# A change to a kernel

A Trainium2 kernel in Tile. Each change is traced through the code before it is run; then its result is given, and at the end why.

## The inputs

From the reference program:

~~~python
kernel_name = 'mk_prb_d2_jaxref_r8_89f004'
~~~

The reference program's inputs, by name, type and shape:

~~~text
L0_attn_x: float32 [2, 1024, 128]
L0_attn_bv_q: float32 [16, 8]
L0_attn_bv_k: float32 [16, 8]
L0_attn_bv_v: float32 [16, 8]
L0_ffn_gw: float32 [128, 32]
L0_ffn_gb: float32 [32]
L0_ffn_w1: float32 [32, 128, 64]
L0_ffn_b1: float32 [32, 64]
L0_ffn_w3: float32 [32, 128, 64]
L0_ffn_b3: float32 [32, 64]
L0_ffn_w2: float32 [32, 64, 128]
L0_ffn_b2: float32 [32, 128]
L0_ffn_sw1: float32 [128, 128]
L0_ffn_sb1: float32 [128]
L0_ffn_sw3: float32 [128, 128]
L0_ffn_sb3: float32 [128]
L0_ffn_sw2: float32 [128, 128]
L0_ffn_sb2: float32 [128]
L1_attn_pos_emb_k: float32 [256, 8]
L1_attn_Wq: float32 [128, 128]
L1_attn_Wk: float32 [128, 128]
L1_attn_Wv: float32 [128, 128]
L1_attn_Wproj: float32 [128, 128]
L1_ffn_gate_w: float32 [16, 128]
L1_ffn_gate_bias: float32 [16]
L1_ffn_gate_proj: float32 [16, 176, 128]
L1_ffn_up_proj: float32 [16, 176, 128]
L1_ffn_down_proj: float32 [16, 128, 176]
L1_ffn_shared_gate_w: float32 [352, 128]
L1_ffn_shared_up_w: float32 [352, 128]
L1_ffn_shared_down_w: float32 [128, 352]
~~~

## The kernel

This version passes the check below. Parts that the changes do not touch are left out, as marked.

~~~python
import math
from contextlib import ExitStack
from functools import partial
import concourse.bass as bass
import concourse.tile as tile
from concourse import mybir
# ... lines 7 to 12 stand in the diff
PSUM = bass.MemoryType.PSUM
DRAM = bass.MemoryType.DRAM
P = 128
D = 128
B = 2
T = 1024
NT = T // P
TB = 512
NB = T // TB
H = 16
HD = D // H
NS = 4
NG = 4
EPS = 1e-5
BIG = 3.0e38
E0, I0, K0, G0, KG0 = 32, 64, 4, 8, 4
E1, I1, K1, G1, KG1 = 16, 176, 4, 4, 2
M0 = E0 * I0 // P
SH1 = 2 * I1
I1H = I1 // 2
WX = 4 * I1H + 2 * D
NBLK = (B * T * K1 + E1 * (P - 1)) // P
NTT = B * NT
NBLK0 = -(-((T * K0 + E0 * (P - 1)) // P) // 4) * 4
NQ0 = NBLK0 // 4
# ... lines 38 to 41 left out
def fused_layers_kernel(ctx: ExitStack, tc: tile.TileContext, a: dict, out: bass.AP):
    nc = tc.nc
    const = ctx.enter_context(tc.tile_pool(name="const", bufs=1))
    l1w = ctx.enter_context(tc.tile_pool(name="w1pool", bufs=1, side="right"))
    moe_pool = tc.tile_pool(name="moe", bufs=2, side="right")
    moe = moe_pool.__enter__()
    dram = ctx.enter_context(tc.tile_pool(name="dram", bufs=1, space=DRAM))
    psum = {}
    def psum_pools(n_big, n_acc, n_ffn, n_sm):
        held = ExitStack()
        for name, n in (("big", n_big), ("acc", n_acc), ("ffn", n_ffn), ("sm", n_sm)):
            if n:
                psum[name] = held.enter_context(tc.tile_pool(name=f"ps_{name}{n_sm}", bufs=n, space=PSUM))
        return held
    def big():
        return psum["big"].tile([P, 2, TB], F32, tag="big", name="big")
    def acc():
        return psum["acc"].tile([P, TB], F32, tag="acc", name="acc")
    def small():
        if "sm" not in psum:
            return big()[:, 0, :]
        return psum["sm"].tile([P, TB], F32, tag="sm", name="sm")
    def quads(t):
        return t.rearrange("p (i c) -> p i c", c=P)
    banks = psum_pools(3, 1, 1, 0)
    early = ctx.enter_context(tc.tile_pool(name="early", bufs=1))
    l0_pool = tc.tile_pool(name="l0", bufs=1)
    l0 = l0_pool.__enter__()
    def load(pool, name, shape, src=None):
        t = pool.tile(shape, F32, tag=name, name=name, bufs=1)
        nc.sync.dma_start(t, a[name] if src is None else src)
        return t
    def load_row(pool, name, n):
        return load(pool, name, [P, n], a[name].partition_broadcast(P))
    xs = [l0.tile([P, NT, D], F32, tag=f"x{b}", name=f"x{b}") for b in range(B)]
    for b, q in ((0, 0), (0, 1), (1, None)):
        t = slice(0, NT) if q is None else slice(4 * q, 4 * q + 4)
        nc.sync.dma_start(xs[b][:, t, :], a["x"][b].rearrange("(i p) d -> p i d", p=P)[:, t, :])
    bvq = load(const, "bv_q", [P, 1])
    bvk = load(const, "bv_k", [P, 1])
# ... lines 82 to 92 stand in the diff
    sw3 = load(l0, "sw3", [P, D])
    sb3 = load(l0, "sb3", [P, 1])
    sw2 = load(l0, "sw2", [P, D])
    sb2 = load(l0, "sb2", [P, 1])
    gate_w = load(l1w, "gate_w", [P, E1])
    gate_b = load_row(l1w, "gate_b", E1)
    sgw = load(moe, "sgw", [P, SH1])
    suw = load(moe, "suw", [P, SH1])
    sdw = moe.tile([P, 3, D], F32, tag="sdw", name="sdw", bufs=1)
    nc.sync.dma_start(sdw[:, 0:2, :], a["sdw"][0:256, :].rearrange("(m p) d -> p m d", p=P))
    nc.sync.dma_start(sdw[0:SH1 - 256, 2, :], a["sdw"][256:SH1, :])
    wq = load(const, "wq", [P, D])
    wk = load(const, "wk", [P, D])
    wv = load(const, "wv", [P, D])
    wp = load(const, "wp", [P, D])
    pos = const.tile([P, 2 * RAD], F32, tag="pos", name="pos")
    for m in range(H):
        nc.sync.dma_start(pos[m * HD:(m + 1) * HD, :], a["posT"])
    ident = const.tile([P, P], F32, tag="ident", name="ident")
    make_identity(nc, ident)
    mask = const.tile([P, NS], F32, tag="mask", name="mask")
    nc.vector.tensor_reduce(
        mask, ident.rearrange("p (r s d) -> p s r d", r=NG, s=NS), AX.XY, ALU.add
    )
    def sign(src, name):
        pos_ = const.tile([P, 1], F32, tag=name + "p", name=name + "p")
        neg_ = const.tile([P, 1], F32, tag=name + "n", name=name + "n")
        sg = const.tile([P, 1], F32, tag=name + "s", name=name + "s")
        nc.vector.tensor_scalar(pos_, src, 0.0, None, ALU.is_gt)
        nc.vector.tensor_scalar(neg_, src, 0.0, None, ALU.is_lt)
        nc.vector.tensor_sub(sg, pos_, neg_)
        return sg
    sq, sk, sv = sign(bvq, "sq"), sign(bvk, "sk"), sign(bvv, "sv")
    sqk = const.tile([P, 1], F32, tag="sqk", name="sqk")
    nc.vector.tensor_mul(sqk, sq, sk)
    mqk = const.tile([P, NS], F32, tag="mqk", name="mqk")
    nc.vector.tensor_scalar(mqk, mask, sqk, None, ALU.mult)
    msv = const.tile([P, NS], F32, tag="msv", name="msv")
    nc.vector.tensor_scalar(msv, mask, sv, None, ALU.mult)
    posd = const.tile([P, 2 * RAD], F32, tag="posd", name="posd")
# ... lines 133 to 136 left out
    is_aux = const.tile([P, NS], F32, tag="is_aux", name="is_aux")
    not_aux = const.tile([P, NS], F32, tag="not_aux", name="not_aux")
    pick = const.tile([P, D], F32, tag="pick", name="pick")
    for s in range(NS):
        rows = ident.rearrange("p (r c) -> p r c", r=NG)[:, :, aux[s]:aux[s] + 1]
        nc.vector.tensor_reduce(is_aux[:, s:s + 1], rows, AX.XY, ALU.add)
# ... lines 143 to 146 left out
    nc.vector.tensor_scalar(not_aux, is_aux, -1.0, 1.0, ALU.mult, ALU.add)
    k_add = const.tile([P, 2, NS], F32, tag="k_add", name="k_add")
    for i, col in enumerate((lo_col, hi_col)):
        nc.vector.tensor_scalar(k_add[:, i, :], not_aux, col, None, ALU.mult)
# ... lines 151 to 153 left out
    rev = const.tile([P, E0], F32, tag="rev", name="rev")
# ... lines 155 to 163 left out
    nc.gpsimd.affine_select(out=lower, in_=lower, pattern=[[1, E1], [-1, E1]], compare_op=ALU.is_ge,
                            fill=0.0, base=-1, channel_multiplier=0)
    filled = l1w.tile([P, NTT], F32, tag="filled", name="filled")
    nc.gpsimd.iota(filled, [[P, NTT]], base=0, channel_multiplier=0, allow_small_or_imprecise_dtypes=True)
    block_no = l1w.tile([P, NBLK], F32, tag="block_no", name="block_no")
    nc.gpsimd.iota(block_no, [[1, NBLK]], base=0, channel_multiplier=0, allow_small_or_imprecise_dtypes=True)
    zeros = const.tile([P, D], F32, tag="zeros", name="zeros")
    nc.gpsimd.memset(zeros, 0.0)
    twice = l0.tile([M0, 2], F32, tag="twice", name="twice")
    nc.gpsimd.iota(twice, [[1, 2]], base=0, channel_multiplier=2, allow_small_or_imprecise_dtypes=True)
    def layernorm(x, xn, pool, tiles=range(NT)):
        st = pool.tile([P, NT, 6], F32, tag="ln_st", name="ln_st")
        mv = pool.tile([P, NT, 2], F32, tag="ln_mv", name="ln_mv")
        for i in tiles:
# ... lines 178 to 194 stand in the diff
                ALU.subtract, ALU.mult,
            )
    def transpose_tokens(xn, xT, blocks=range(NB)):
        for q in blocks:
            ps = quads(small())
            for i in range(4):
                t = 4 * q + i
                nc.tensor.transpose(ps[:, i, :], xn[:, t * D:(t + 1) * D], ident)
            dst = quads(xT[:, q * TB:(q + 1) * TB])
            if q % 2:
                nc.scalar.copy(dst, ps)
            else:
                nc.vector.tensor_copy(dst, ps)
    def spread(col, n):
        return col.unsqueeze(2).to_broadcast([P, col.shape[1], n])
    def top_k(work, n_rows, n, k, pool, tag, each=None):
# ... lines 211 to 214 left out
        for j in range(k):
# ... lines 216 to 218 left out
            nc.vector.tensor_tensor(eq, eq, order, ALU.mult)
# ... lines 220 to 230 left out
            if j < k - 1:
                nc.vector.scalar_tensor_tensor(work, one, -BIG, work, ALU.mult, ALU.add)
# ... lines 233 to 264 left out
    def gate_logits(xT, w, n):
        ps = small()[:, 0:NT * n].rearrange("p (t n) -> p t n", n=n)
# ... lines 267 to 269 left out
    def keep_rows(eng, dst, y, rows, first):
        if first:
            eng.tensor_scalar(dst, y, rows, None, ALU.mult)
        else:
            eng.scalar_tensor_tensor(dst, y, rows, dst, ALU.mult, ALU.add)
    units, opened, closed, last_exp = [], [], [0], {}
    later = []
    def ffn_block(parts, xT, tok, yT, bias_mm, out_bias):
        held = {}
        for i, part in enumerate(parts):
            units.append((part, xT, tok, held, i == 0, i == len(parts) - 1, yT, bias_mm, out_bias))
    def open_unit(weigh=nc.gpsimd):
        (m, wa, wb, w2m, ba, bb, rows), xT, tok = units[len(opened)][:3]
        if rows is not None:
            cb = moe.tile([P, TB], F32, tag="cb", name="cb", bufs=3)
            for lo, hi, src in rows:
                nc.sync.dma_start(cb[lo:hi, :], src[tok:tok + TB].partition_broadcast(hi - lo))
        hh = big()
        nc.tensor.matmul(hh[0:m, 0, :], wa, xT, start=True, stop=True)
        nc.tensor.matmul(hh[0:m, 1, :], wb, xT, start=True, stop=True)
        sg = moe.tile([P, TB], F32, tag="sg", name="sg")
        t = moe.tile([P, TB], F32, tag="t", name="t")
        h = moe.tile([P, TB], F32, tag="h", name="h", bufs=4)
# ... lines 293 to 301 stand in the diff
            nc.vector.scalar_tensor_tensor(h[0:m], hh[0:m, 1, :], bb, t[0:m], ALU.add, ALU.mult)
        if rows is not None:
            weigh.tensor_mul(h[0:m], h[0:m], cb[0:m])
        opened.append(h)
    def close_unit():
        (m, _, _, w2m, _, _, _), _, _, held, first, last, yT, bias_mm, out_bias = units[closed[0]]
        h = opened[closed[0]]
        opened[closed[0]] = None
        closed[0] += 1
        if first:
            held["y"] = psum["ffn"].tile([P, TB], F32, tag="ffn", name="ffn")
        y = held["y"]
        nc.tensor.matmul(y, w2m, h[0:m], start=first, stop=last and bias_mm is None)
        if last:
            yT = yT()
            if bias_mm is not None:
                nc.tensor.matmul(y, bias_mm[0], bias_mm[1], start=False, stop=True)
            if out_bias is not None:
                nc.vector.tensor_scalar(yT, y, out_bias, None, ALU.add)
            else:
                nc.scalar.copy(yT, y)
# ... lines 323 to 326 left out
    slots0_x = dram.tile([NBLK0 * P, D], F32, tag="slots0_x", name="slots0_x")
    slots0_y = dram.tile([NBLK0 * P, D], F32, tag="slots0_y", name="slots0_y")
    cw0_rows = dram.tile([E0, T], F32, tag="cw0", name="cw0")
    xn0, xT0, cwT0 = {}, {}, {}
    U32 = mybir.dt.uint32
    def regroup0(i):
        by_row = wx0.rearrange("(e p) w -> p e w", p=P)
        if i < 2:
            nc.sync.dma_start(by_row[:, :, P + i * I0:P + (i + 1) * I0],
                              a[("w1", "w3")[i]].rearrange("p (e w) -> p e w", e=E0))
        else:
            lo, c = ((0, slice(0, P)), (I0, slice(2 * P, 3 * P)))[i - 2]
            nc.sync.dma_start(wx0.rearrange("(e p) w -> e p w", p=P)[:, lo:lo + I0, c],
                              a["w2"].rearrange("(e p) d -> e p d", p=I0))
            nc.sync.dma_start(by_row[I0 - lo:P - lo, :, c], zeros[0:I0].unsqueeze(1).to_broadcast([I0, E0, D]))
# ... lines 342 to 347 left out
    def normed0(b, tiles):
        if b not in xn0:
            xn0[b] = l0.tile([P, T], F32, tag=f"xn{b}", name=f"xn{b}")
        layernorm(xs[b], xn0[b], l0, tiles)
    def turned0(b, blocks):
        if b not in xT0:
            xT0[b] = l0.tile([P, T], F32, tag=f"xT{b}", name=f"xT{b}")
        transpose_tokens(xn0[b], xT0[b], blocks)
    cw_of = {}
    def gate0(b):
        ps = gate_logits(xT0[b], gw, E0)
# ... lines 359 to 361 left out
        nc.vector.tensor_tensor(sc, ps, gb.unsqueeze(1).to_broadcast([P, NT, E0]), ALU.add)
# ... lines 363 to 366 left out
        nc.vector.tensor_reduce(red, sc, AX.X, ALU.add)
        nc.vector.reciprocal(red, red)
        nc.vector.tensor_tensor(sc, sc, spread(red, E0), ALU.mult)
# ... lines 370 to 377 left out
        nc.vector.tensor_scalar(less, keep, -1.0, BIG, ALU.add, ALU.mult)
        wide = [P, NT, G0, E0 // G0]
        s4, w4 = (t.rearrange("p t (g m) -> p t g m", g=G0) for t in (sc, work[:, :, 0:E0]))
        nc.vector.tensor_tensor(w4, s4, keep.unsqueeze(3).to_broadcast(wide), ALU.mult)
        nc.vector.tensor_tensor(w4, w4, less.unsqueeze(3).to_broadcast(wide), ALU.add)
        yield
        if b == 0:
# ... lines 385 to 388 left out
            nc.vector.scalar_tensor_tensor(cw, rest[:, :, 0:E0], GONE, sc, ALU.is_equal, ALU.mult)
# ... lines 390 to 400 left out
            nc.vector.tensor_tensor(chosen0[j], number.unsqueeze(1).to_broadcast([P, NT, E0]),
                                    spread(which[:, :, j], E0), ALU.is_equal)
            if j % 2:
                yield
        nc.vector.tensor_add(some0, chosen0[0], chosen0[1])
        nc.vector.tensor_add(some0, some0, chosen0[2])
        yield
        nc.vector.tensor_add(some0, some0, chosen0[3])
        cw = cw_of[b] = l0.tile([P, NT, E0], F32, tag="cw", name="cw")
        nc.vector.tensor_mul(cw, some0, sc)
    chosen0 = [l0.tile([P, NT, E0], F32, tag=f"chosen0{j}", name=f"chosen0{j}") for j in range(K0)]
    some0 = l0.tile([P, NT, E0], F32, tag="some0", name="some0")
    share0 = moe.tile([P, NT, K0], F32, tag="share0", name="share0", bufs=1)
# ... lines 414 to 426 stand in the diff
        for q in range(NB):
            ps = quads(small())
            for i in range(4):
                nc.tensor.transpose(ps[0:E0, i, :], cw_of[b][:, 4 * q + i, :], ident)
            nc.vector.tensor_copy(quads(cwT0[b][:, q * TB:(q + 1) * TB]), ps[0:E0])
        if b == 0:
            nc.sync.dma_start(cw0_rows, cwT0[b])
    def counted0(b):
        ps = small()
        some = some0.rearrange("p t e -> p (t e)")
        for i, m in enumerate((ahead, ones)):
            nc.tensor.matmul(ps[:, i * NT * E0:(i + 1) * NT * E0], m, some, start=True, stop=True)
        counted[b] = [l0.tile([P, NT, E0], F32, tag=n, name="counted") for n in ("sc", "work")]
        for i, t in enumerate(counted[b]):
            nc.vector.tensor_copy(t.rearrange("p t e -> p (t e)"), ps[:, i * NT * E0:(i + 1) * NT * E0])
    def sort0(b):
        yield
        rank, in_tile = counted[b]
        at = l0.tile([P, NT, E0], F32, tag="rest", name="at0")
# ... lines 446 to 456 left out
        nc.vector.tensor_reduce(n_blk, full, AX.X, ALU.add)
# ... lines 458 to 467 left out
        nc.vector.tensor_scalar(first, first, float(P), None, ALU.mult)
        nc.vector.tensor_tensor(at, at, first.unsqueeze(1).to_broadcast([P, NT, E0]), ALU.add)
        yield
        slot = l0.tile([P, NT, K0], F32, tag="slot0f", name="slot0f")
        for j in range(K0):
            nc.vector.tensor_mul(some0, chosen0[j], at)
            nc.vector.tensor_reduce(slot[:, :, j], some0, AX.X, ALU.add)
            yield
        nc.vector.tensor_copy(slot0, slot)
        row = l0.tile([P, NBLK0], F32, tag="row0f", name="row0f")
        for lo in range(0, NBLK0, NT):
            nc.vector.tensor_tensor(rank, end.unsqueeze(1).to_broadcast([P, NT, E0]),
                                    spread(block_no[:, lo:lo + NT], E0), ALU.is_le)
            nc.vector.tensor_reduce(row[:, lo:lo + NT], rank, AX.X, ALU.add)
            if lo // NT % 2:
                yield
        nc.vector.tensor_scalar(row, row, float(E0 - 1), None, ALU.min)
        nc.vector.tensor_scalar(row0, row[0:1, :], float(P), None, ALU.mult)
        hot[b] = l0.tile([M0, 2, NBLK0], F32, tag="hot", name="hot")
        for i in range(2):
            nc.vector.tensor_scalar(hot[b][:, i, :], row[0:M0, :], twice[:, i:i + 1], None, ALU.is_equal)
    def biased0(b):
        ps = small()
        for m in range(2):
# ... lines 492 to 498 stand in the diff
    scatters0 = []
    def scatter0(b, i):
        t, j = i // K0, i % K0
        d = nc.gpsimd.indirect_dma_start(
            slots0_x[:, :], bass.IndirectOffsetOnAxis(ap=slot0[:, t, j:j + 1], axis=0),
            xn0[b][:, t * D:(t + 1) * D], None
        )
        tc.declare_no_dep(d.ins, group="scatters0", reason="every choice has a slot of its own")
        tc.add_to_no_dep_group("scatters0", d.ins)
        scatters0.append(d.ins.name)
# ... lines 509 to 520 stand in the diff
                mybir.DependencyClass.Sync, mybir.DependencyReason.DATA), reason="any slot")
        for k, row in enumerate(rows):
            nc.sync.dma_start(w[:, k, :], wx0[bass.ds(row, P), k % 2 * P:(k % 2 + 2) * P])
        quad_w[g], quad_x[g] = w, x
    def turn0(g):
        ps = quads(psum["ffn"].tile([P, TB], F32, tag="ffn", name="turn"))
        x = quad_x.pop(g)
        for i in range(4):
            nc.tensor.transpose(ps[:, i, :], x[:, i, :], ident)
        quad_xT[g] = moe.tile([P, 4, P], F32, tag="sg", name="bxT0")
        nc.vector.tensor_copy(quad_xT[g], ps)
    def hidden0(g):
        ps = psum["ffn"].tile([P, TB], F32, tag="ffn", name="hidden").rearrange("p (m j c) -> p m j c", m=2, j=2)
        w, xT = quad_w[g], quad_xT.pop(g)
        for j in range(2):
            for m in range(2):
                for h in range(2):
                    c = (1 - h) * P + m * I0
                    nc.tensor.matmul(ps[I0 * h:I0 * (h + 1), m, j, :], w[:, 2 * j + h, c:c + I0],
                                     xT[:, 2 * j + h, :], start=True, stop=True)
        t = moe.tile([P, 4, P], F32, tag="h", name="bh0", bufs=4)
        sg, quad_h[g] = t[:, 0:2, :], t[:, 2:4, :]
        for j in range(2):
            ba, bb = (bias0[:, m, 2 * g + j:2 * g + j + 1] for m in range(2))
            e = nc.scalar.activation(sg[:, j, :], ps[:, 0, j, :], AF.Sigmoid, bias=ba)
            last_exp["name"] = e.ins.name
            nc.vector.scalar_tensor_tensor(sg[:, j, :], ps[:, 0, j, :], ba, sg[:, j, :], ALU.add, ALU.mult)
            nc.vector.scalar_tensor_tensor(quad_h[g][:, j, :], ps[:, 1, j, :], bb, sg[:, j, :], ALU.add, ALU.mult)
    def outputs0(g):
        ps = small()
# ... lines 551 to 555 left out
        y = moe.tile([P, 4, P], F32, tag="cb", name="by0", bufs=3)
        nc.scalar.copy(y, quads(ps))
        nc.sync.dma_start(slots0_y[4 * g * P:4 * (g + 1) * P, :].rearrange("(i p) d -> p i d", p=P), y)
    fetched0 = {}
    def gather0(b, i):
        t, j = i // K0, i % K0
        y = moe.tile([P, D], F32, tag="got0", name="got0", bufs=6)
        d = nc.gpsimd.indirect_dma_start(
            y, None, slots0_y[:, :], bass.IndirectOffsetOnAxis(ap=slot0[:, t, j:j + 1], axis=0)
        )
        paced(d)
        fetched0[b, i] = y
    def gathered0(b, i):
        t, j = i // K0, i % K0
        x = xs[b][:, t, :]
# ... lines 571 to 577 stand in the diff
        def output(q):
            yT0[b, q] = moe.tile([P, TB], F32, tag="yT", name="yT")
            return yT0[b, q]
        for q in range(NB):
            ffn_block(parts, xT0[b][:, q * TB:(q + 1) * TB], q * TB, partial(output, q),
                      (b2, cwT0[b][:, q * TB:(q + 1) * TB]), sb2)
    attn0, yT0, masked, y_of, at_of = {}, {}, {}, {}, {}
    steps0 = [(b, s, q, kt) for b in range(B) for s in range(NS) for q in range(NB)
              for kt in range(4 * (q + 1))]
    def scores0(i):
        b, s, q, kt = steps0[i]
        if kt == 0:
            if q == 0:
                masked[b, s] = l0.tile([P, T], F32, tag="qm", name="qm", bufs=2)
            c = slice(q * TB, (q + 1) * TB)
            nc.vector.tensor_scalar(masked[b, s][:, c], xT0[b][:, c], mqk[:, s:s + 1], None, ALU.mult)
            if s == q == 0:
                attn0[b] = l0.tile([P, T], F32, tag="attn", name="attn")
        off = max(0, kt * P - q * TB)
        halves = [big(), big()]
        for r in (2, 3, 0, 1):
            g = slice(32 * r, 32 * r + 32)
            nc.tensor.matmul(
                halves[r // 2][:, r % 2, off:TB], xT0[b][g, kt * P:(kt + 1) * P],
                masked[b, s][g, q * TB + off:(q + 1) * TB], start=True, stop=True,
            )
        at = l0.tile([P, NG, TB], F32, tag="at", name="at", bufs=2)
# ... lines 605 to 613 left out
            )
        at_of[i] = at
    def values0(i):
        b, s, q, kt = steps0[i]
        off = max(0, kt * P - q * TB)
        last = 4 * (q + 1) - 1
        if kt == 0:
            y_of[b, s, q] = acc()
        y, at = y_of[b, s, q], at_of.pop(i)
        for r in range(NG):
            nc.tensor.matmul(
                y[32 * r:32 * r + 32, off:TB], xn0[b][:, kt * P + 32 * r:kt * P + 32 * r + 32],
                at[:, r, off:TB], start=(kt == 0), stop=(kt == last),
            )
# ... lines 628 to 639 stand in the diff
            nc.vector.tensor_add(x2s[b][:, 4 * q:4 * q + 4, :], xs[b][:, 4 * q:4 * q + 4, :], ps)
    def normed1(b, tiles=range(NT)):
# ... lines 642 to 650 stand in the diff
        ps = gate_logits(xT1[b], gate_w, E1)
        sc = l1w.tile([P, NT, E1], F32, tag="sc", name="sc1")
        sf = l1w.tile([P, NT, E1], F32, tag="sf", name="sf1")
        red = l1w.tile([P, NT], F32, tag="red", name="red1")
        nc.scalar.activation(sc, ps, AF.Sigmoid)
        nc.vector.tensor_tensor(sf, sc, gate_b.unsqueeze(1).to_broadcast([P, NT, E1]), ALU.add)
        keep = yield from top_groups(sf, E1, G1, KG1, l1w, "g1")
        wide = [P, NT * G1, E1 // G1]
        kw = keep.rearrange("p t g -> p (t g)").unsqueeze(2).to_broadcast(wide)
        s4 = sf.rearrange("p t (g m) -> p (t g) m", g=G1)
        nc.vector.tensor_tensor(s4, s4, kw, ALU.mult)
        mine = slice(b * NT, (b + 1) * NT)
        yield from top_k(sf, NT, E1, K1, l1w, "e1", [t[:, mine, :] for t in chosen])
        for j in range(K1):
            nc.vector.tensor_mul(sf, chosen[j][:, mine, :], sc)
            nc.vector.tensor_reduce(share[:, mine, j], sf, AX.X, ALU.add)
            yield
        nc.vector.tensor_reduce(red, share[:, mine, :], AX.X, ALU.add)
        nc.vector.tensor_scalar(red, red, 1e-20, None, ALU.add)
        nc.vector.reciprocal(red, red)
        nc.vector.tensor_tensor(share[:, mine, :], share[:, mine, :], spread(red, K1), ALU.mult)
    slot_of = l1w.tile([P, NTT, K1], U32, tag="slot_of", name="slot_of")
    weight_row = l1w.tile([1, NBLK], U32, tag="weight_row", name="weight_row")
    def sort1():
        wide = [P, NTT, E1]
        some = l1w.tile(wide, F32, tag="some", name="some")
        at = l1w.tile(wide, F32, tag="at", name="at1")
        count = l1w.tile([P, 4, E1], F32, tag="count", name="count")
        n_tok, n_blk, start_, end_ = (count[:, i, :] for i in range(4))
        slot = l1w.tile([P, NTT, K1], F32, tag="slot", name="slot")
# ... lines 681 to 685 left out
        ps = small()
# ... lines 687 to 699 left out
        nc.vector.tensor_reduce(n_blk, some, AX.X, ALU.add)
        yield
        nc.vector.tensor_tensor(some, lower, n_blk.unsqueeze(1).to_broadcast(by_e), ALU.mult)
        nc.vector.tensor_reduce(start_, some, AX.X, ALU.add)
        nc.vector.tensor_add(end_, start_, n_blk)
        nc.vector.tensor_scalar(start_, start_, float(P), None, ALU.mult)
        yield
        nc.vector.tensor_tensor(at, at, start_.unsqueeze(1).to_broadcast(wide), ALU.add)
        for j in range(K1):
            nc.vector.tensor_mul(some, chosen[j], at)
            nc.vector.tensor_reduce(slot[:, :, j], some, AX.X, ALU.add)
# ... lines 711 to 713 left out
        for lo in range(0, NBLK, NTT):
# ... lines 715 to 718 left out
            nc.vector.tensor_reduce(row[:, lo:lo + n], some[:, 0:n, :], AX.X, ALU.add)
            yield
        nc.vector.tensor_scalar(row, row, float(E1 - 1), float(P), ALU.min, ALU.mult)
# ... lines 722 to 737 left out
    def scatter(i):
        t, j = i // K1, i % K1
        x = xn1[t // NT][:, (t % NT) * D:(t % NT + 1) * D]
# ... lines 741 to 743 left out
        tc.declare_no_dep(d.ins, group="scatters", reason="every choice has a slot of its own")
        tc.add_to_no_dep_group("scatters", d.ins)
        scatters.append(d.ins.name)
# ... lines 747 to 755 left out
    def gathered(i):
        t, j = i // K1, i % K1
        x = x2s[t // NT][:, t % NT, :]
        y = fetched.pop(i)
        nc.gpsimd.tensor_scalar(y, y, share[:, t, j:j + 1], None, ALU.mult)
# ... lines 761 to 763 left out
    def result(b, q):
        (nc.sync if b else nc.gpsimd).dma_start(out[b, q * TB:(q + 1) * TB, :].rearrange("(i p) d -> p i d", p=P),
                          x2s[b][:, 4 * q:4 * q + 4, :])
    held = {}
    block_w, block_x, block_xT, block_h, block_y, first_row = {}, {}, {}, {}, {}, {}
    def fetch_w(i):
        if i >= NBLK:
            return
        if i % 6 < 4:
            t = const.tile([P, T], F32, tag=("xn10", "xn11", "xT10", "xT11")[i % 6], name="blockw")
        else:
            t = held["p"][i % 2][:, 0:T]
        if i % 4 == 0:
            n = min(4, NBLK - i)
            _, rows = nc.values_load_multi_w_load_instructions(
# ... lines 779 to 784 left out
    def fetch_x(g):
# ... lines 786 to 788 left out
        if g < 2:
            t = quads(pools["late"].tile([P, TB], F32, tag=("x0", "yu")[g], name="bx"))
        else:
            t = quads(held["p"][0][:, T + TB * (g % 2):T + TB * (g % 2 + 1)])
# ... lines 793 to 799 left out
    def turn_x(g):
# ... lines 801 to 803 left out
        ps = quads(small())
# ... lines 805 to 807 left out
        t = quads(held["p"][1][:, T + TB * (g % 2):T + TB * (g % 2 + 1)])
        nc.scalar.copy(t[:, 0:n, :], ps[:, 0:n, :])
        block_xT[g] = t
    def hidden(i):
        w, xT = block_w[i], block_xT[i // 4][:, i % 4, :]
        ps = quads(small())[0:I1H]
        for j in range(4):
            nc.tensor.matmul(ps[:, j, :], w[:, j * I1H:(j + 1) * I1H], xT, start=True, stop=True)
        sg = w[0:I1H, WX:WX + 2 * P].rearrange("p (i c) -> p i c", c=P)
        h = pools["late"].tile([P, 2, P], F32, tag="bh", name="bh", bufs=3)[0:I1H]
        nc.scalar.activation(sg, ps[:, 0:2, :], AF.Sigmoid)
        nc.vector.tensor_mul(sg, ps[:, 0:2, :], sg)
        nc.vector.tensor_mul(h, ps[:, 2:4, :], sg)
        block_h[i] = h
    def outputs(i):
        g, n = i // 4, min(4, NBLK - i // 4 * 4)
        if i % 4 == 0:
            block_y[g] = quads(small())
        ps, h, w = block_y[g], block_h.pop(i), block_w.pop(i)
# ... lines 827 to 829 left out
        if i % 4 == n - 1:
            t = quads(pools["late"].tile([P, TB], F32, tag="yu", name="by"))
            nc.scalar.copy(t[:, 0:n, :], ps[:, 0:n, :])
# ... lines 833 to 835 left out
    def experts():
        held["p"] = [pools["late"].tile([P, NG * TB], F32, tag="p", name="room", bufs=2) for _ in range(2)]
# ... lines 838 to 850 left out
    def folded1(b, q):
        ps = quads(small())
        for i in range(4):
            nc.tensor.transpose(ps[:, i, :], yT1[b, q][:, i * P:(i + 1) * P], ident)
        x = x2s[b][:, 4 * q:4 * q + 4, :]
        nc.vector.tensor_add(x, x, ps)
    def blocks1(b, blocks=range(NB)):
        parts = []
        for m in range(3):
            n = min(P, SH1 - m * P)
            parts.append((n, sgw[:, m * P:m * P + n], suw[:, m * P:m * P + n], sdw[0:n, m, :], None, None, None))
        def output(q):
            yT1[b, q] = moe.tile([P, TB], F32, tag="yT", name="yT")
            later.append([2, folded1, (b, q)])
            return yT1[b, q]
        for q in blocks:
            ffn_block(parts, xT1[b][:, q * TB:(q + 1) * TB], None, partial(output, q), None, None)
    groups = [(b, s, q) for b in range(B) for s in range(NS) for q in range(NB)]
    LEAD = 10
    full, head, near, qa, negmax, yacc, probs = {}, {}, {}, {}, {}, {}, {}
    attn = {}
    pools = {}
    N_BOUNCE = 10
# ... lines 874 to 879 stand in the diff
                nc.gpsimd.memset(t, 0.0)
                negmax[s, i] = t
    def bounce_rows(i):
        t = dram.tile([NG, P, W], F32, tag=f"bounce{i}", name=f"bounce{i}")
        for r in range(NG):
            nc.sync.dma_start(t[r, :, 0:P - 1], zeros[:, 0:P - 1])
        bounces.append(t)
    def four_banks():
        if "sm" in psum:
            return [small() for _ in range(NG)]
        pairs = [big(), big()]
        return [pairs[r // 2][:, r % 2, :] for r in range(NG)]
    def rows_of(r):
        return slice(32 * r, 32 * r + 32)
    def projections(b):
        qf = early.tile([P, T], F32, tag="qf", name="qf")
        kf = early.tile([P, T], F32, tag="kf", name="kf")
        v = early.tile([P, NT, D], F32, tag="vf", name="vf")
        for q in range(NB):
            c = slice(q * TB, (q + 1) * TB)
            ps = small()
            nc.tensor.matmul(ps, wq, xT1[b][:, c], start=True, stop=True)
            nc.scalar.mul(qf[:, c], ps, 1.0 / math.sqrt(HD))
            ps = small()
            nc.tensor.matmul(ps, wk, xT1[b][:, c], start=True, stop=True)
            nc.scalar.copy(kf[:, c], ps)
            ps = quads(small())
            for i in range(4):
                t = q * TB + i * P
                nc.tensor.matmul(ps[:, i, :], xT1[b][:, t:t + P], wv, start=True, stop=True)
            nc.scalar.copy(v[:, 4 * q:4 * q + 4, :], ps)
        full[b] = qf, kf, v
    def queries(b, s):
        qs = early.tile([P, T], F32, tag="qs", name="qs", bufs=2)
        nc.vector.tensor_scalar(qs, full[b][0], mask[:, s:s + 1], None, ALU.mult)
        head[b, s] = (qs,)
    def operands(b, s):
        l1 = pools["l1"]
        _, kf, v = full[b]
        ks = []
        for i, name in enumerate(("kls", "khs")):
            t = l1.tile([P, T], F32, tag=name, name=name, bufs=2)
            nc.gpsimd.tensor_scalar(t, kf, not_aux[:, s:s + 1], k_add[:, i, s:s + 1], ALU.mult, ALU.add)
            ks.append(t)
# ... lines 924 to 929 left out
    def by_position(n, pair):
        b, s, q = groups[n]
        qs = head[b, s][0]
        ps = [t.rearrange("p (j w) -> p j w", j=2) for t in four_banks()]
# ... lines 934 to 940 left out
        for r in range(NG):
            nc.scalar.copy(rel[:, :, r, 0:2 * RAD], ps[r])
# ... lines 943 to 961 left out
    def positions(n, pair):
        by_position(n, pair)
# ... lines 964 to 968 left out
    def scan(n, i, half):
        b, s, q = groups[n]
        l1 = pools["l1"]
        qs, kl, kh, _ = head[b, s]
        qt = 4 * q + i
        ps = four_banks()
# ... lines 975 to 990 left out
        for k0, k1, close in pieces:
            slot = len(used)
            used.append(slot)
            for r in range(NG):
                part = ps[r][:, (k0 - lo) * P:(k1 - lo) * P]
                if close:
                    junk = l1.tile([P, NEAR], F32, tag="junk", name="junk")
                    w0 = (k0 - (qt - 1)) * P
                    nc.vector.tensor_tensor_reduce(
                        junk[:, 0:(k1 - k0) * P], part, near[n, i][:, r, w0:w0 + (k1 - k0) * P],
                        1.0, -BIG, ALU.add, ALU.max, mx[:, r, slot:slot + 1],
# ... lines 1002 to 1007 left out
    def augment(n):
        b, s, q = groups[n]
        ps = small()
# ... lines 1011 to 1017 left out
    def scores(n, kt):
        b, s, q = groups[n]
        _, kl, kh, _ = head[b, s]
        ps = [small() for _ in range(NG)]
# ... lines 1022 to 1055 left out
    def unload(n):
        b, s, q = groups[n]
        late = pools["late"]
        if s == q == 0:
            attn[b] = [late.tile([P, T], F32, tag=name, name=name) for name in ("attn1", "sums")]
        yu = late.tile([P, TB], F32, tag="yu", name="yu")
        nc.scalar.copy(yu, yacc[n])
        for dst, rows in zip(attn[b], (mask, is_aux)):
            keep_rows(nc.vector, dst[:, q * TB:(q + 1) * TB], yu, rows[:, s:s + 1], s == 0)
    def finish(b, q):
        y, sums = attn[b]
        for i in range(4):
            c = slice(q * TB + i * P, q * TB + (i + 1) * P)
            ps = small()
            nc.tensor.matmul(ps[:, 0:P], pick, sums[:, c], start=True, stop=True)
            inv = pools["late"].tile([P, P], F32, tag="inv", name="inv", bufs=2)
            nc.vector.reciprocal(inv, ps[:, 0:P])
            nc.vector.tensor_mul(y[:, c], y[:, c], inv)
    def project(b, q):
        y = attn[b][0]
        ps = quads(small())
        for i in range(4):
            c = slice(q * TB + i * P, q * TB + (i + 1) * P)
            nc.tensor.matmul(ps[:, i, :], y[:, c], wp, start=True, stop=True)
        x = x2s[b][:, 4 * q:4 * q + 4, :]
        nc.vector.tensor_add(x, x, ps)
        if b:
            result(b, q)
    begin = {}
    def at_step(t, f, *args):
        begin.setdefault(t, []).append((f, args))
    for n, (b, s, q) in enumerate(groups):
        t0 = 8 * n - LEAD
        if q == 0:
            if s == 0:
                at_step(t0 - 8, projections, b)
            at_step(t0 - 7, queries, b, s)
# ... lines 1093 to 1099 stand in the diff
        extra.setdefault((c, slot), []).append((f, args))
    def one_part(gen):
        next(gen, None)
    MID, END = 1, 2
    FIRST, LAST = range(NT // 2), range(NT // 2, NT)
    def every(c0, gen, per):
        for n in range(20):
            at(c0 + int(n / per), one_part, gen, slot=MID)
    at(0, normed0, 0, FIRST)
    at(0, turned0, 0, (0,))
    at(1, normed0, 0, LAST)
    at(3, turned0, 0, (1,))
    every(4, gate0(0), 1.75)
# ... lines 1113 to 1121 stand in the diff
        at(16 + 3 * i, regroup0, i)
    at(13, normed0, 1, FIRST)
    at(14, normed0, 1, LAST)
    at(15, turned0, 1, (0,), slot=END)
    at(16, turned0, 1, (1,), slot=END)
# ... lines 1127 to 1140 stand in the diff
        at(c - 1, turn0, g, slot=END)
    DONE = QUADS + 3 * (NQ0 - 1) // 2 + 1
    at(DONE, outputs0, NQ0 - 1, slot=END)
# ... lines 1144 to 1155 stand in the diff
        at(30 + N_BOUNCE + i, clear, i)
    for i in range(4):
        at(62 + 4 * i, regroup, i)
# ... lines 1159 to 1194 stand in the diff
    def events(c, slot):
        for f, args in extra.get((c, slot), ()):
            f(*args)
    with tc.manual_schedule(engines={mybir.EngineType.PE}):
        for c in range(max(extra)[0] + 1):
            events(c, 0)
            if c < N_ATT:
                scores0(c)
            events(c, MID)
            if 0 < c <= N_ATT:
                values0(c - 1)
            events(c, END)
            for entry in list(later):
                entry[0] -= 1
# ... lines 1209 to 1211 left out
        for _, f, args in later:
# ... lines 1213 to 1227 left out
    def beside(t, f, *args):
        aside.setdefault(t, []).append((f, args))
    def routing():
        yield from gate1(1)
        yield from sort1()
    route = routing()
    def route_on(last=False):
        for _ in route:
# ... lines 1236 to 1249 left out
    with tc.manual_schedule(engines={mybir.EngineType.PE}):
        near_by(1, 1)
        for t in range(N_STEPS + 1):
# ... lines 1253 to 1256 left out
            for f, args in before:
                if f is not positions:
# ... lines 1259 to 1270 left out
            for f, args in before:
                if f is positions:
# ... lines 1273 to 1289 left out
def kernel(**inputs):
# ... lines 1291 to 1295 left out
    laid = {
# ... lines 1297 to 1302 left out
        "w1": g[f0 + "w1"].transpose(1, 0, 2).reshape(D, E0 * I0),
        "b1": g[f0 + "b1"].reshape(M0, P).T,
        "w3": g[f0 + "w3"].transpose(1, 0, 2).reshape(D, E0 * I0),
        "b3": g[f0 + "b3"].reshape(M0, P).T,
        "w2": g[f0 + "w2"].reshape(E0 * I0, D),
# ... lines 1308 to 1314 left out
        "posT": g["L1_attn_pos_emb_k"].T,
        "wq": g["L1_attn_Wq"].T,
        "wk": g["L1_attn_Wk"].T,
        "wv": g["L1_attn_Wv"].T,
        "wp": g["L1_attn_Wproj"].T,
        "gate_w": g[f1 + "gate_w"].T,
        "gate_b": g[f1 + "gate_bias"],
        "gproj": g[f1 + "gate_proj"].reshape(E1 * I1, D).T,
        "uproj": g[f1 + "up_proj"].reshape(E1 * I1, D).T,
        "dproj": g[f1 + "down_proj"].transpose(0, 2, 1).reshape(E1 * I1, D),
        "sgw": g[f1 + "shared_gate_w"].T,
        "suw": g[f1 + "shared_up_w"].T,
        "sdw": g[f1 + "shared_down_w"].T,
# ... lines 1328 to 1336 left out
    out = nc.dram_tensor("out_0_dram", (B, T, D), F32, kind="ExternalOutput").ap()
# ... lines 1338 to 1341 left out
~~~

## The check

Each version is built for the chip and then run in the instruction-level simulator with its race detector on. The run must end, and the outputs must be finite and agree with the reference within bounds. A version can fail by a data race, a semaphore race, a deadlock, NaN or inf, wrong values, a read of memory that it has not written, or a refusal by the build. The simulator fills memory that was never written with NaN and refuses most reads of bytes that still belong to an earlier tile. Tile gives a tile its slot at its first write; tiles of one tag take their slots in the order in which the code first writes them, while other ready work may be reordered; a deadlock over slots is found when the kernel is built.

## Change 1, to the kernel above

~~~diff
--- before.py
+++ after.py
@@ -7,6 +7,7 @@
 from concourse.masks import make_identity
 from concourse._compat import with_exitstack
 F32 = mybir.dt.float32
+I32 = mybir.dt.int32
 AF = mybir.ActivationFunctionType
 ALU = mybir.AluOpType
 AX = mybir.AxisListType
@@ -82,11 +83,12 @@
     bvv = load(const, "bv_v", [P, 1])
     gw = load(l0, "gw", [P, E0])
     gb = load_row(l0, "gb", E0)
-    w1 = load(l0, "w1", [P, E0 * I0])
-    w3 = load(l0, "w3", [P, E0 * I0])
+    w1, w3 = ([load(l0, f"{n}{i}", [P, E0 * I0 // 2], a[n][:, i * E0 * I0 // 2:(i + 1) * E0 * I0 // 2])
+               for i in range(2)] for n in ("w1", "w3"))
     b1 = load(l0, "b1", [P, M0])
     b3 = load(l0, "b3", [P, M0])
-    w2 = load(l0, "w2", [P, M0, D], a["w2"].rearrange("(m p) d -> p m d", p=P))
+    w2 = [load(l0, f"w2{i}", [P, M0 // 2, D], a["w2"].rearrange("(m p) d -> p m d", p=P)[:, i * M0 // 2:(i + 1) * M0 // 2])
+          for i in range(2)]
     b2 = load(l0, "b2", [E0, D])
     sw1 = load(l0, "sw1", [P, D])
     sb1 = load(l0, "sb1", [P, 1])
@@ -178,17 +180,18 @@
             nc.vector.bn_stats(st[:, i, :], x[:, i, :])
             nc.vector.bn_aggr(mv[:, i, :], st[:, i, :])
         var = pool.tile([P, NT], F32, tag="ln_var", name="ln_var")
-        root = pool.tile([P, NT], F32, tag="ln_root", name="ln_root")
         t = pool.tile([P, NT], F32, tag="ln_t", name="ln_t")
         rstd = pool.tile([P, NT], F32, tag="ln_rstd", name="ln_rstd")
         c = slice(tiles[0], tiles[-1] + 1)
         nc.vector.tensor_scalar(var[:, c], mv[:, c, 1], EPS, None, ALU.add)
-        nc.scalar.activation(root[:, c], var[:, c], AF.Sqrt)
-        nc.vector.reciprocal(t[:, c], root[:, c])
-        nc.vector.tensor_mul(t[:, c], t[:, c], var[:, c])
-        nc.vector.tensor_add(t[:, c], t[:, c], root[:, c])
-        nc.vector.tensor_scalar(t[:, c], t[:, c], 0.5, None, ALU.mult)
-        nc.vector.reciprocal(rstd[:, c], t[:, c])
+        bits = t.bitcast(I32)[:, c]
+        nc.vector.tensor_scalar(bits, var.bitcast(I32)[:, c], 1, None, ALU.arith_shift_right)
+        nc.vector.tensor_scalar(rstd.bitcast(I32)[:, c], bits, -1.0, float(0x5F3759DF), ALU.mult, ALU.add)
+        for _ in range(3):
+            nc.vector.tensor_mul(t[:, c], rstd[:, c], rstd[:, c])
+            nc.vector.tensor_mul(t[:, c], t[:, c], var[:, c])
+            nc.vector.tensor_scalar(t[:, c], t[:, c], -0.5, 1.5, ALU.mult, ALU.add)
+            nc.vector.tensor_mul(rstd[:, c], rstd[:, c], t[:, c])
         for i in tiles:
             nc.vector.tensor_scalar(
                 xn[:, i * D:(i + 1) * D], x[:, i, :], mv[:, i, 0:1], rstd[:, i:i + 1],
@@ -293,9 +296,10 @@
         if ba is None:
             e = nc.scalar.activation(sg[0:m], hh[0:m, 0, :], AF.Sigmoid)
             last_exp["name"] = e.ins.name
-            nc.scalar.copy(t[0:m], hh[0:m, 1, :])
+            if weigh is nc.gpsimd:
+                nc.scalar.copy(t[0:m], hh[0:m, 1, :])
             nc.vector.tensor_mul(sg[0:m], hh[0:m, 0, :], sg[0:m])
-            nc.gpsimd.tensor_mul(h[0:m], t[0:m], sg[0:m])
+            weigh.tensor_mul(h[0:m], t[0:m] if weigh is nc.gpsimd else hh[0:m, 1, :], sg[0:m])
         else:
             nc.scalar.activation(sg[0:m], hh[0:m, 0, :], AF.Sigmoid, bias=ba)
             nc.vector.scalar_tensor_tensor(t[0:m], hh[0:m, 0, :], ba, sg[0:m], ALU.add, ALU.mult)
@@ -414,13 +418,14 @@
     slot0 = moe.tile([P, NT, K0], U32, tag="slot0", name="slot0", bufs=1)
     row0 = l0.tile([1, NBLK0], U32, tag="row0", name="row0")
     bias0 = l0.tile([P, 2, NBLK0 // 2], F32, tag="bias0", name="bias0")
+    b13 = []
     def turned_biases():
         t = l0.tile([M0, 2, P], F32, tag="b13", name="b13")
         ps = quads(small())
         for i, bias in enumerate((b1, b3)):
             nc.tensor.transpose(ps[0:M0, i, :], bias, ident)
         nc.vector.tensor_copy(t, ps[0:M0, 0:2, :])
-        return t
+        b13.append(t)
     counted, hot = {}, {}
     def weights_turned0(b):
         cwT0[b] = l0.tile([E0, T], F32, tag="cwT", name="cwT")
@@ -492,7 +497,7 @@
             for h in range(2):
                 for i in range(2):
                     nc.tensor.matmul(
-                        ps[I0 * h:I0 * (h + 1), m * NBLK0 // 2:(m + 1) * NBLK0 // 2], b13[:, m, I0 * i:I0 * (i + 1)],
+                        ps[I0 * h:I0 * (h + 1), m * NBLK0 // 2:(m + 1) * NBLK0 // 2], b13[0][:, m, I0 * i:I0 * (i + 1)],
                         hot[b][:, i, :].rearrange("p (j h) -> p h j", h=2)[:, h, :], start=(i == 0), stop=(i == 1),
                     )
         nc.vector.tensor_copy(bias0.rearrange("p m j -> p (m j)"), ps[:, 0:NBLK0])
@@ -509,12 +514,13 @@
         paced(d)
     quad_w, quad_x, quad_xT, quad_h = {}, {}, {}, {}
     def fetch0(g):
-        w = l0.tile([P, 4, 2 * P], F32, tag=("w1", "w3", "w2")[g % 3], name="bw0")
+        w = l0.tile([P, 4, 2 * P], F32, tag=("w10", "w11", "w30", "w31", "w20", "w21")[g % 6], name="bw0")
         _, rows = nc.values_load_multi_w_load_instructions(
             row0[0:1, 4 * g:4 * g + 4], engines=[mybir.EngineType.SP], min_val=0, max_val=(E0 - 1) * P,
             skip_runtime_bounds_check_because="no more than the last expert's by the minimum above",
         )
-        x = moe.tile([P, 4, P], F32, tag="t", name="bx0")
+        pool, tag = ((moe, "t"), (moe, "t"), (l0, "xn0"), (l0, "xT0"))[g % 4]
+        x = pool.tile([P, 4, P], F32, tag=tag, name="bx0")
         d = nc.sync.dma_start(x, slots0_x[4 * g * P:4 * (g + 1) * P, :].rearrange("(i p) d -> p i d", p=P))
         for name in scatters0:
             tc.add_manual_dep(d.ins, name, mybir.DependencyInfo(
@@ -571,7 +577,7 @@
         nc.vector.scalar_tensor_tensor(x, fetched0.pop((b, i)), share0[:, t, j:j + 1], x, ALU.mult, ALU.add)
     def blocks0(b):
         parts = [
-            (P, w1[:, m * P:(m + 1) * P], w3[:, m * P:(m + 1) * P], w2[:, m, :], b1[:, m:m + 1],
+            (P, *(w[2 * m // M0][:, m * P % T:m * P % T + P] for w in (w1, w3)), w2[2 * m // M0][:, m % (M0 // 2), :], b1[:, m:m + 1],
              b3[:, m:m + 1], [(0, I0, cw0_rows[2 * m]), (I0, P, cw0_rows[2 * m + 1])])
             for m in range(M0) if b == 0
         ] + [(P, sw1, sw3, sw2, sb1, sb3, None)]
@@ -628,12 +634,13 @@
         if kt == last:
             keep_rows(nc.vector, attn0[b][:, q * TB:(q + 1) * TB], y, msv[:, s:s + 1], s == 0)
     x2s, xT1, xn1 = {}, {}, {}
-    def added0(b):
-        for q in range(NB):
+    def added0(b, blocks=range(NB)):
+        for q in blocks:
             nc.gpsimd.tensor_add(yT0[b, q], yT0[b, q], attn0[b][:, q * TB:(q + 1) * TB])
-    def merged0(b):
-        x2s[b] = const.tile([P, NT, D], F32, tag=f"x2{b}", name=f"x2{b}")
-        for q in range(NB):
+    def merged0(b, blocks):
+        if b not in x2s:
+            x2s[b] = const.tile([P, NT, D], F32, tag=f"x2{b}", name=f"x2{b}")
+        for q in blocks:
             ps = quads(small())
             for i in range(4):
                 nc.tensor.transpose(ps[:, i, :], yT0[b, q][:, i * P:(i + 1) * P], ident)
@@ -642,9 +649,10 @@
         if b not in xn1:
             xn1[b] = const.tile([P, T], F32, tag=f"xn1{b}", name="xn1")
         layernorm(x2s[b], xn1[b], moe, tiles)
-    def turned1(b):
-        xT1[b] = const.tile([P, T], F32, tag=f"xT1{b}", name=f"xT1{b}")
-        transpose_tokens(xn1[b], xT1[b])
+    def turned1(b, blocks=range(NB)):
+        if b not in xT1:
+            xT1[b] = const.tile([P, T], F32, tag=f"xT1{b}", name=f"xT1{b}")
+        transpose_tokens(xn1[b], xT1[b], blocks)
     chosen = [l1w.tile([P, NTT, E1], F32, tag=f"chosen{j}", name=f"chosen{j}") for j in range(K1)]
     share = l1w.tile([P, NTT, K1], F32, tag="share", name="share")
     def gate1(b):
@@ -874,6 +882,7 @@
     bounces = []
     def opened1():
         pools["l1"] = ctx.enter_context(tc.tile_pool(name="l1", bufs=1))
+    def cleared1():
         for s in range(NS):
             for i in range(4):
                 t = pools["l1"].tile([P, D], F32, tag=f"negmax{s}{i}", name=f"negmax{s}{i}")
@@ -1093,7 +1102,6 @@
             at_step(t0 - 7, operands, b, s)
         for pair in range(2):
             at_step(8 * n - 15 + 5 * pair, positions, n, pair)
-    b13 = turned_biases()
     N_ATT = len(steps0)
     extra = {}
     def at(c, f, *args, slot=0):
@@ -1113,9 +1121,12 @@
     U0, HALF = 13, NB * (M0 + 1)
     at(12, weights_turned0, 0)
     at(U0, blocks0, 0)
+    QUADS = 57
+    SPAN = QUADS - 4 - U0
     for i in range(HALF):
-        at(U0 + i, open_unit, nc.gpsimd if U0 + i < 30 else nc.vector, slot=MID)
-        at(U0 + 2 + i, close_unit, slot=END)
+        c = U0 + i * SPAN // HALF
+        at(c, open_unit, nc.gpsimd if c < 30 else nc.vector, slot=MID)
+        at(c + 2, close_unit, slot=END)
     for i in range(NBLK0 // 8):
         at(10 + i, clear0, i)
     for i in range(4):
@@ -1127,14 +1138,14 @@
     every(17, gate0(1), 2)
     at(25, counted0, 1, slot=MID)
     every(26, sort0(1), 2)
-    at(33, biased0, 1, slot=MID)
+    at(32, turned_biases, slot=MID)
+    at(34, biased0, 1, slot=MID)
     for i in range(NT * K0):
         at(33 + 5 * i // 9, scatter0, 1, i, slot=END)
-    QUADS = 54
-    at(49, weights_turned0, 1, slot=END)
+    at(55, weights_turned0, 1, slot=END)
     for g in range(NQ0):
         c = QUADS + 3 * g // 2
-        at(c - 3, fetch0, g, slot=END)
+        at(c - 5, fetch0, g, slot=END)
         at(c, hidden0, g, slot=MID)
         if g:
             at(c, outputs0, g - 1, slot=END)
@@ -1144,12 +1155,12 @@
     for i in range(NT * K0):
         at(DONE + 2 + i // 2, gather0, 1, i, slot=END)
         at(DONE + 4 + i // 2, gathered0, 1, i, slot=END)
-    at(50, added0, 0)
-    at(51, merged0, 0, slot=END)
-    at(53, normed1, 0, FIRST)
-    at(55, normed1, 0, LAST)
-    at(58, turned1, 0, slot=END)
-    every(60, gate1(0), 1)
+    at(56, added0, 0)
+    at(57, merged0, 0, (0, 1), slot=END)
+    at(58, normed1, 0, FIRST)
+    at(60, normed1, 0, LAST)
+    at(62, turned1, 0, slot=END)
+    every(63, gate1(0), 1)
     for i in range(N_BOUNCE):
         at(30 + i, bounce_rows, i)
     for i in range(-(-NBLK // 4)):
@@ -1159,36 +1170,43 @@
     at(DONE, blocks1, 0, (0,))
     at(DONE, blocks0, 1)
     at(DONE, blocks1, 0, (1,))
-    at(DONE + 2, projections, 0, slot=MID)
-    at(DONE + 2, queries, 0, 0, slot=END)
+    for i in range(8):
+        c = DONE + 1 + 2 * i
+        at(c, open_unit, nc.vector, slot=MID)
+        at(c + 2, close_unit, slot=END)
+    at(DONE - 4, projections, 0, slot=MID)
+    at(DONE - 2, queries, 0, 0, slot=END)
     for i in range(3):
-        at(DONE + 7 + 3 * i, by_position, i // 2, i % 2, slot=END)
-    for i in range(5):
-        at(DONE + 4 + 3 * i, open_unit, slot=MID)
-        at(DONE + 6 + 3 * i, close_unit, slot=END)
-    at(N_ATT, open_unit, slot=MID)
-    at(N_ATT + 1, added0, 1)
-    at(N_ATT + 1, open_unit, slot=MID)
-    at(N_ATT + 2, merged0, 1)
-    at(N_ATT + 2, close_unit)
-    at(N_ATT + 2, open_unit)
+        at(DONE + 2 + 4 * i, by_position, i // 2, i % 2, slot=END)
+    at(90, added0, 1, (0,))
+    at(91, merged0, 1, (0,), slot=END)
+    at(92, normed1, 1, FIRST)
+    at(94, turned1, 1, (0,), slot=END)
+    at(95, blocks1, 1, (0,))
+    at(N_ATT + 1, added0, 1, (1,))
+    at(N_ATT + 1, open_unit, nc.vector, slot=MID)
+    at(N_ATT + 2, merged0, 1, (1,))
+    at(N_ATT + 2, normed1, 1, LAST)
+    at(N_ATT + 2, open_unit, nc.gpsimd, slot=MID)
     at(N_ATT + 3, lambda: l0_pool.__exit__(None, None, None))
     at(N_ATT + 3, opened1)
     for n, pair in ((0, 0), (0, 1), (1, 0)):
         at(N_ATT + 3, near_by, n, pair)
     at(N_ATT + 3, operands, 0, 0)
+    at(N_ATT + 3, cleared1)
     at(N_ATT + 3, close_unit)
-    at(N_ATT + 3, normed1, 1)
-    at(N_ATT + 4, close_unit)
+    at(N_ATT + 3, open_unit, nc.gpsimd)
+    at(N_ATT + 4, close_unit, slot=END)
+    at(N_ATT + 4, turned1, 1, (1,), slot=MID)
+    at(N_ATT + 5, blocks1, 1, (1,))
+    at(N_ATT + 5, close_unit, slot=END)
     SCAN = N_ATT + 5
     for m in range(LEAD):
         at(SCAN + m, scan, m // 8, m % 8 // 2, m % 2, slot=END)
     at(SCAN + 1, by_position, 1, 1, slot=MID)
-    at(SCAN + 2, turned1, 1, slot=MID)
-    at(SCAN + 3, blocks1, 1)
-    for i in range(6):
-        at(SCAN + 3 + i, open_unit, slot=MID)
-        at(SCAN + 5 + i, close_unit, slot=END)
+    for i in range(3):
+        at(SCAN + 1 + 2 * i, open_unit, nc.gpsimd, slot=MID)
+        at(SCAN + 3 + 2 * i, close_unit, slot=END)
     at(SCAN + 4, queries, 0, 1)
     at(SCAN + 4, operands, 0, 1)
     at(SCAN + 8, augment, 0, slot=MID)
~~~

### Trace

1. Inventory, in diff order.
 - `I32` is added. `w1`, `w3` and `w2` become two halves each, under l0 tags w10, w11, w30, w31, w20, w21.
 - `layernorm` drops `ln_root` and the Sqrt, and uses int32 views of `var`, `t` and `rstd` plus three Newton trips on Vector.
 - `open_unit` skips the copy into `t` when `weigh` is Vector, and Vector then reads `hh` in PSUM.
 - `turned_biases` appends to `b13` and moves to cycle 32; `biased0` moves to 34.
 - `fetch0` rotates `w` over six tags and `x` over moe `t`, l0 `xn0` and l0 `xT0`.
 - `blocks0` indexes the halves.
 - `added0`, `merged0` and `turned1` take blocks. `cleared1` is split off.
 - The FFN units of batch 0 are stretched: `SPAN = QUADS - 4 - U0`, QUADS 57. `added0(0)` moves from 50 to 56, `weights_turned0(1)` from 49 to 55, and the tail is laid out again.

2. Half weights. `E0 * I0 // 2` = 1024, so each w1/w3 half is [P, 1024]; a w2 half is [P, 8, 128], also 1024 floats. `bw0` is [P, 4, 256] = 1024 floats, an equal size. In `blocks0`, m=0 gives half 0, columns 0:128; m=7 gives half 0, 896:1024; m=8 gives half 1, 0:128; m=15 gives half 1, 896:1024. `w2` takes m % 8. The starred tuple still has seven members. The indices hold.

3. Layernorm. Is every column read after a write? `bits` is the slice `c` of `t`, written from `var[:, c]`; `rstd[:, c]` comes from `bits`; the Newton trips stay within `c`. The magic constant loses low bits because the Vector ALU computes in fp32 (the Trainium skill, VectorE: DVE Perf Modes, says integers are exact only below 2^24). That is only a seed error of order 100 units in the last place, which Newton removes. The values hold.

4. Vector branch of `open_unit`. `tensor_mul(h, hh[.., 1, :], sg)` has one PSUM input and one SBUF input. The Trainium skill's PSUM page allows Vector one PSUM tensor input, so the operand is legal. GpSimd keeps reading the SBUF copy `t`.

5. Biases. `b13` is written at 32 MID and read at 34 MID. `hot[1]` comes from `sort0(1)`, two parts a cycle from 26; its reader moved one cycle later, so the margin grew.

6. `fetch0` tags. Batch 0 units: HALF = 2 * 17 = 34, SPAN = 40, c = 13 + 40i // 34. i=0 gives 13, i=17 gives 33, i=33 gives 13 + 38 = 51; closes come at c + 2, the last at 53. The first fetch is at 52 into w10, whose last reader is the q=1 unit with m=7, opened well before. w20 is reused by g=4 at 58, after the close at 53. `xn0` is reused by g=2 at 55; batch 0's last value step, 47, runs in cycle 48. `xT0` is reused by g=3 at 56, after the open at 51. Group g+6 is fetched at c(g)+4, after `outputs0(g)`. These rotations close.

7. Which other single-buffer tiles pass from batch 0 to batch 1 while the FFN is stretched? `cwT`: the batch 1 tile is written at 55, and the last bias matmul of batch 0 is at 53, which closes. `attn` is another: `attn0[b] = l0.tile([P, T], F32, tag="attn", name="attn")`, in a pool with bufs=1.

8. Last readers of `attn0[0]`: `nc.gpsimd.tensor_add(yT0[b, q], yT0[b, q], attn0[b][...])` for q = 0 and 1, now at cycle 56. The q=1 add also reads `yT0[0, 1]`, which `close_unit` writes for unit 33 after its last matmul into `y`. That close is at 53 END.

9. First write of `attn0[1]`. `steps0` has 4 + 8 = 12 steps per s, so 48 per batch. Step 48 is (1,0,0,0) and step 51 is (1,0,0,3), where `kt == last`. `values0(c - 1)` runs step 51 in cycle 52 and calls `keep_rows(nc.vector, attn0[1][:, 0:512], y, ...)` with first true. This needs the slot of `attn0[0]`, freed only after both adds of step 8. Trace order alone (52 before 56) is not yet a cycle, because Vector and GpSimd work that is ready may be reordered.

10. Can the adds move ahead of the blocked write? Tensor is traced under `tc.manual_schedule(engines={mybir.EngineType.PE})`, so its order is the code's. Cycle 53 issues `values0(52)` between MID and END. Step 52 is (1,0,1,0), so kt == 0 and it takes `acc()`. `psum_pools(3, 1, 1, 0)` gives acc one buffer. Its first matmul therefore needs `y_of[1,0,0]` released, and that tile's last reader is the blocked `keep_rows` of cycle 52.

11. The close of unit 33 stands behind that matmul on Tensor, at 53 END. The chain is: `keep_rows` (52) waits for the q=1 add on `attn0[0]`; the add waits for `yT0[0, 1]`; that waits for the unit 33 matmul; that stands behind `values0(52)` on Tensor; and `values0(52)` waits for the acc bank held by `keep_rows`. The ring is closed. In the earlier timing the last close was at 13 + 33 + 2 = 48 and the add at 50, both before cycle 52, so no such ring existed.

12. The tail, briefly. Fourteen units (8 + 3 + 3) meet fourteen opens and fourteen closes. Tag `yT` (bufs 2) goes yT1[0,0] at 87, yT0[1,0] at 89, yT0[1,1] at 91, yT1[0,1] at 97; each earlier holder is folded or merged beforehand. `added0(1, (0,))` at 90 follows step 87's rows in cycle 88, and `added0(1, (1,))` at 97 follows step 95's rows in cycle 96. Nothing else is seen there.

13. Weighing: the only fault found is the ring over the `attn` slot and the single acc bank. It rests on printed lines, and no reordering off Tensor can break it, since each edge is a data need, a slot need or the fixed Tensor order. The slot allocation should hit it while the kernel is being built, before any value is computed. The forecast is a deadlock.

Verdict before the run: it deadlocks (chance of passing: 4 in 100).

### Result

The version deadlocked.

~~~text
DeadlockException: Deadlock detected!
Tile qm_3039 (needed by I-3040, InstTensorScalarPtr from kernel.py::599) is waiting for a slot of tag 'qm' (without tag= or offset=, a tile's tag is its name) of pool 'l0' (bufs=2); all of that tag's slots are held by qm_1933, qm_2435.
Tile bx0_2359 (needed by I-2360, InstDMACopy from kernel.py::524) is waiting for a slot of tag 't' of pool 'moe' (bufs=2); all of that tag's slots are held by bx0_2090, bx0_2125.
Tile attn_1935 (needed by I-2078, InstTensorScalarPtr from kernel.py::275) is waiting for a slot of tag 'attn' (without tag= or offset=, a tile's tag is its name) of pool 'l0' (bufs=1); all of that tag's slots are held by attn_299.
Tile bx0_2528 (needed by I-2529, InstDMACopy from kernel.py::524) is waiting for a slot of tag 'xn0' of pool 'l0' (bufs=1); all of that tag's slots are held by bx0_2182.
Tile bw0_2518 (needed by I-2530, InstDMACopy from kernel.py::529) is waiting for a slot of tag 'w10' of pool 'l0' (bufs=1); all of that tag's slots are held by bw0_2080.
Tile bx0_2566 (needed by I-2567, InstDMACopy from kernel.py::524) is waiting for a slot of tag 'xT0' of pool 'l0' (bufs=1); all of that tag's slots are held by bx0_2222.
Tile acc_2106 (needed by I-2107, InstMatmult from kernel.py::630) is waiting for a slot of tag 'acc' (without tag= or offset=, a tile's tag is its name) of pool 'ps_acc0' (bufs=1); all of that tag's slots are held by acc_1994.
If the tiles on a line above must be live at the same time, raise bufs= for their tag or give some of them another tag.
  line 1356, in kernel: with tile.TileContext(nc) as tc:
~~~

## Trying a fix

Steps 8 to 11 found it: I-2078 waits for `attn_1935` behind `attn_299`; I-2107 waits for `acc_2106` behind `acc_1994`. `QUADS = 57` also gives DONE 80, so `gathered0` for tile 7 lands at 98 and 99 END, after `merged0` at 98.

~~~diff
--- before.py
+++ after.py
@@ -1122,5 +1122,5 @@
     at(12, weights_turned0, 0)
     at(U0, blocks0, 0)
-    QUADS = 57
+    QUADS = 55
     SPAN = QUADS - 4 - U0
     for i in range(HALF):
@@ -1156,5 +1156,5 @@
         at(DONE + 2 + i // 2, gather0, 1, i, slot=END)
         at(DONE + 4 + i // 2, gathered0, 1, i, slot=END)
-    at(56, added0, 0)
+    at(52, added0, 0)
     at(57, merged0, 0, (0, 1), slot=END)
     at(58, normed1, 0, FIRST)
~~~

SPAN is 38, so the last open is at 49 and its close at 51 END. The adds at 52 slot 0 then precede `keep_rows` in code order. DONE is 78; the last `gathered0` is at 97 END, before the merge at 98 and the pool's exit at 99. No tile grows. The first fetch moves to 50 END, registered behind the last scatter of that slot. Left-out lines and the rearranged tail remain the risk. Chance of passing: 77 in 100.

The patched version passed the check.

The run confirms that the two edits together build and pass; the patched version was not run on a chip. The patch cures the ring and keeps the change, giving up two cycles of the stretched FFN and of the later start of the quads. The late `gathered0` calls never showed in a run, so that reading rests on the printed cycles; moving the gather loop alone could also mend them. Neither hunk was tested alone.

## Why change 1 failed

One rule decides it. A producer that the old holder of a slot still needs has to stand, in the fixed Tensor order, ahead of the first matmul that waits on the new holder. This comes from the buffer counts and the manual schedule. Before the change unit 33 closed at 48 and the adds stood at 50, both ahead of the step in cycle 52.

A second rule had no part in this deadlock. It concerns the tail, where the deadlock would hide a fault. `gathered0` adds into `xs`, and Tile follows reads and writes in code order, so `merged0` takes only what was added earlier in the code. With QUADS 54, DONE was 77 and the last gather was added at 77 + 4 + 15 = 96, ahead of the merge at 98. With 57 the merge would miss tile 7, and two additions would come after `l0_pool` exits. No run showed this.

On a chip. The build stops while the instructions are being ordered, so no program exists and nothing reaches a chip.

The trace in hindsight. The deadlock's cause was reached; steps 9 to 11 decided it. Step 12 fell short: it followed `yT` and the adds but not `gathered0`, whose last calls the change moved to 98 and 99 END, past the merge and the pool's exit. The try found that. Step 5 leans on `sort0` yields that are partly left out. The rotations of step 6 named no further fault, and the pass of the patched version, which keeps them, agrees.

To carry over. When producer work is stretched across the point where the next batch first writes a single-buffered tile, find the last producer that the old tile's reader needs. Check that it stands, in the fixed Tensor order, before the first matmul whose PSUM slot depends on that new write. When a shared offset such as `QUADS` moves, also recount the last call of every loop built on it against readers placed by another constant, such as `N_ATT`.
